# A change to a kernel

A Trainium2 kernel in Tile. Each change is traced through the code before it is run; then its result is given, and at the end why.

## The inputs

The reference program's inputs, by name, type and shape:

~~~text
x: float32 [8, 512, 256]
ctx_1024: float32 [8, 64, 256]
mask_BxSxS2_ik1: int32 [8, 512, 64]
L0_attn_W_q: float32 [256, 256]
L0_attn_W_k: float32 [256, 256]
L0_attn_W_v: float32 [256, 256]
L0_attn_W_o: float32 [256, 256]
L0_attn_W_down_kv: float32 [256, 64]
L0_attn_W_up_k: float32 [64, 256]
L0_attn_W_up_v: float32 [64, 256]
L0_ffn_W_exp: float32 [256, 1024]
L0_ffn_b_exp: float32 [1024]
L0_ffn_up_weights: float32 [10, 512, 2, 2]
L0_ffn_up_bias: float32 [1024]
L0_ffn_down_weights: float32 [10, 512, 2, 2]
L0_ffn_W_con: float32 [1024, 256]
L0_ffn_b_con: float32 [256]
L0_ffn_down_bias: float32 [256]
L1_attn_wq: float32 [1024, 256]
L1_attn_w_kv_down: float32 [128, 256]
L1_attn_w_k_up: float32 [1024, 128]
L1_attn_w_v_up: float32 [1024, 128]
L1_attn_wo: float32 [256, 1024]
L1_xattn_Wq1: float32 [256, 512]
L1_xattn_Wk1: float32 [256, 512]
L1_xattn_Wv1: float32 [256, 512]
L1_xattn_Wk2: float32 [256, 512]
L1_xattn_Wv2: float32 [256, 512]
L1_xattn_Wo: float32 [512, 256]
L1_xattn_bo: float32 [256]
L1_ffn_gamma: float32 [256]
L1_ffn_beta: float32 [256]
L1_ffn_router_w: float32 [8, 256]
L1_ffn_W1: float32 [8, 256, 1024]
L1_ffn_W2: float32 [8, 1024, 256]
~~~

## The kernel

This version passes the check below. Parts that the changes do not touch are left out, as marked.

~~~python
from contextlib import ExitStack, contextmanager
from functools import partial
import numpy as np
import concourse.bass as bass
import concourse.tile as tile
from concourse import mybir
from concourse._compat import with_exitstack
from concourse.masks import make_identity
F32 = mybir.dt.float32
I32 = mybir.dt.int32
AF = mybir.ActivationFunctionType
ALU = mybir.AluOpType
AX = mybir.AxisListType
PSUM = bass.MemoryType.PSUM
P = 128
S = 512
D = 256
S2 = 64
NT = S // P
KC = D // P
NEG = -1.0e30
LN_EPS = 1e-5
SLOT = 2048
BLK = 256
def _pipeline(units, stages, later=None, pieces=1):
    units = list(units)
    for step in range(len(units) + len(stages) - 1):
        for k, stage in enumerate(stages):
            if 0 <= step - k < len(units):
                stage(*units[step - k])
        for _ in range(pieces):
            if later:
                later.pop(0)()
    while later:
        later.pop(0)()
@with_exitstack
def decoder_kernel(ctx: ExitStack, tc: tile.TileContext, a: dict, out: bass.AP):
    nc = tc.nc
    NB = a["x"].shape[0]
    NE = a["mo_w1"].shape[0]
    REGION = NB * S
    NBLK = 2 * REGION // BLK + NE - 1
    ROW = D + NE + 1
    pe, act, dve, pool, sp = nc.tensor, nc.scalar, nc.vector, nc.gpsimd, nc.sync
    const = ctx.enter_context(tc.tile_pool(name="const", bufs=1))
    ring = ctx.enter_context(tc.tile_pool(name="ring", bufs=8))
    work = ctx.enter_context(tc.tile_pool(name="work", bufs=2))
    pp = {}
    @contextmanager
    def psum(name, s, t, o):
        with (
            tc.tile_pool(name=f"ps_s{name}", bufs=s, space=PSUM) as pp["s"],
            tc.tile_pool(name=f"ps_t{name}", bufs=t, space=PSUM) as pp["t"],
            tc.tile_pool(name=f"ps_o{name}", bufs=o, space=PSUM) as pp["o"],
        ):
            yield
    def phase(name):
        return tc.tile_pool(name=name, bufs=2, side="right", reuse_waits="tile")
    def slot(name):
        return ring.tile([P, SLOT], F32, tag="slot", name=name)
    def s_tile(name):
        return pp["s"].tile([P, 2, 512], F32, tag="s", name=name)
    def t_tile(name):
        return pp["t"].tile([P, 4, P], F32, tag="t", name=name)
    def o_tile(name):
        return pp["o"].tile([P, 512], F32, tag="o", name=name)
    n_evac = [0]
    def evac(dst, src):
        n_evac[0] += 1
        if n_evac[0] % 2:
            dve.tensor_copy(dst, src)
        else:
            act.copy(dst, src)
    ident = const.tile([P, P], F32, name="ident")
    make_identity(nc, ident)
    mhalf = const.tile([P, NT], F32, name="mhalf")
    pool.memset(mhalf, -0.5)
    one = const.tile([1, 1], F32, name="one")
    pool.memset(one, 1.0)
    row16 = const.tile([P, 4], F32, name="row16")
# ... lines 81 to 84 left out
    aug = const.tile([P, 1], F32, name="aug")
    dve.tensor_reduce(aug, row16, AX.X, ALU.add)
    noaug = const.tile([P, 1], F32, name="noaug")
    dve.tensor_scalar(noaug, aug, -1.0, 1.0, ALU.mult, ALU.add)
    xs = [const.tile([P, NT, D], F32, name=f"x{b}") for b in range(NB)]
    def load_x(b):
        sp.dma_start(out=xs[b], in_=a["x"][b].rearrange("(i p) d -> p i d", p=P))
    load_x(0)
    def rows(w):
        return w.rearrange("(c p) n -> p c n", p=P)
    w0 = slot("w0")
# ... lines 96 to 104 left out
    wo0 = const.tile([P, KC, D], F32, name="wo0")
    decay = slot("decay").rearrange("p (i n) -> p i n", i=NT)
    sp.dma_start(out=wkT, in_=rows(a["l0_wkT"]))
    sp.dma_start(out=wvT, in_=rows(a["l0_wvT"]))
    sp.dma_start(out=wdown, in_=rows(a["l0_wdown"]))
    sp.dma_start(out=wq0, in_=rows(a["l0_wq"]))
    sp.dma_start(out=wupk, in_=a["l0_wupk"])
    sp.dma_start(out=wupv, in_=a["l0_wupv"])
    sp.dma_start(out=fall, in_=a["decay"][0].partition_broadcast(P))
    sp.dma_start(out=rise, in_=a["decay"][S - 1].partition_broadcast(P))
# ... lines 115 to 117 left out
    sp.dma_start(out=decay, in_=a["decay"].rearrange("(i p) n -> p i n", p=P))
    sp.dma_start(out=wo0, in_=rows(a["l0_wo"]))
    for b in range(1, NB):
        load_x(b)
    wup = slot("wup").rearrange("p (c n) -> p c n", c=KC)
    wdnT = slot("wdnT").rearrange("p (c n) -> p c n", c=KC)
    sp.dma_start(out=wup, in_=rows(a["ff_wexp"]))
    sp.dma_start(out=wdnT, in_=rows(a["ff_wconT"]))
    upb = const.tile([P, 8], F32, name="upb")
    sp.dma_start(out=upb, in_=a["ff_upb"].rearrange("(c p) -> p c", p=P))
    dnb = const.tile([P, D], F32, name="dnb")
    dnb2 = work.tile([P, D], F32, tag="r", name="dnb2", bufs=1)
    sp.dma_start(out=dnb, in_=a["ff_bcon"].partition_broadcast(P))
    sp.dma_start(out=dnb2, in_=a["ff_dbias"].partition_broadcast(P))
    pool.tensor_tensor(dnb, dnb, dnb2, ALU.add)
    bo1 = const.tile([P, D], F32, name="bo1")
    sp.dma_start(out=bo1, in_=a["xa_bo"].partition_broadcast(P))
    ctxT = const.tile([P, KC, NB * S2], F32, name="ctxT")
    sp.dma_start(out=ctxT, in_=rows(a["ctxT"]))
    small = const.tile([P, 16], F32, name="small")
    sp.dma_start(out=small, in_=a["small"])
    hmask, rev = small[:, 0:8], small[:, 8:16]
    def transposed(dst, src, width=D):
        for c in range(width // P):
            t = t_tile("tT")
            for i in range(NT):
                pe.transpose(t[:, i, :], src[:, i, c * P : (c + 1) * P], ident)
            evac(dst[:, c, :], t.rearrange("p i n -> p (i n)"))
    def x_transposed(b):
        xT = work.tile([P, KC, S], F32, tag="xT", name="xT")
        transposed(xT, xs[b])
        return xT
    def normed(dst, r, on_act=False):
        st = work.tile([P, NT, 6], F32, tag="st", name="st")
        mv = work.tile([P, NT, 2], F32, tag="mv", name="mv")
        ve = work.tile([P, NT], F32, tag="ve", name="ve")
        rs = work.tile([P, NT], F32, tag="rs", name="rs")
# ... lines 155 to 168 left out
    def r_tile():
        return work.tile([P, NT, D], F32, tag="r", name="r", bufs=1)
# ... lines 171 to 192 left out
    def p_tile(n=S, bufs=3):
        return ph.tile([P, 2, n], F32, tag="p", name="p", bufs=bufs)
    def pt_tile():
        return ph.tile([P, 2, NT, P], F32, tag="pt", name="pt")
    def col(name, n):
        return work.tile([P, n], F32, tag=name, name=name, bufs=4)
# ... lines 199 to 219 left out
    def probs_transposed(p, pt, n):
        for j in range(2):
            t = t_tile("tP")
            for k in range(n):
                pe.transpose(t[:, k, :], p[:, j, k * P : (k + 1) * P], ident)
            evac(pt[:, j, 0:n, :], t[:, 0:n, :])
    def butterfly_ops(bfly, bias_row, ahead=4):
        def in_turn(*operands):
            tc.keep_in_program_order(pool.tensor_tensor(*operands))
        def coef(name, k, at, rows_):
            w = bfly.tile([P, 512], F32, tag="coef", name="coef", bufs=ahead + 1)
            sp.dma_start(out=w[0:rows_], in_=a[name][k, at].partition_broadcast(rows_))
            return w
        def stage(name, k, ys, cross):
# ... lines 234 to 236 left out
            for y, rows_, n in ys:
                v = y.rearrange("p c (k two s) -> p c k two s", two=2, s=stride)
                va, vb = [[v[:, c, :, j, :] for c in range(n)] for j in range(2)]
                def temp(name):
                    t = bfly.tile([P, KC, 512], F32, tag=name, name=name, bufs=1)
                    return [t[0:rows_, c].rearrange("p (k s) -> p k s", s=stride) for c in range(n)]
                def scaled_by(dst, src, w, rows_=rows_):
                    in_turn(dst, src, w[0:rows_].rearrange("p (k s) -> p k s", s=stride), ALU.mult)
# ... lines 245 to 251 left out
        def stages():
            row = bias_row.unsqueeze(1)
            for k in range(10):
                yield from stage("ff_upw", k, ((wup, P, KC), (row, 1, 1)), (1, 2))
            for k in reversed(range(10)):
                yield from stage("ff_dnw", k, ((wdnT, P, KC),), (2, 1))
# ... lines 258 to 272 left out
    def qk_tiles():
        q = ph.tile([P, S], F32, tag="q", name="q")
        k = ph.tile([P, S], F32, tag="k", name="k")
        return q, k
    def l0_prepare(b):
        def turn(c):
            if c == 0:
                live["xT", b] = work.tile([P, KC, S], F32, tag="xT", name="xT")
            t = t_tile("tT")
            for i in range(NT):
                pe.transpose(t[:, i, :], xs[b][:, i, c * P : (c + 1) * P], ident)
            act.copy(live["xT", b][:, c, :], t.rearrange("p i n -> p (i n)"))
        def latent():
            xT = live["xT", b]
            latT = work.tile([P, S], F32, tag="lat", name="lat")
            o = t_tile("o_lat").rearrange("p i n -> p (i n)")
            for k in range(KC):
                pe.matmul(o[0:64, :], lhsT=wlat[:, k, :], rhs=xT[:, k, :], start=(k == 0), stop=(k == KC - 1))
            act.copy(latT[0:64, :], o[0:64, :])
            live["lat", b] = latT
        def values():
# ... lines 294 to 308 left out
            live["att", b] = work.tile([P, NT, D], F32, tag="att", name="att")
        return [partial(turn, 0), partial(turn, 1), latent, values]
    def l0_project(b, g):
        xT, latT = live["xT", b], live["lat", b]
        q, k = qk_tiles()
        s = s_tile("s_qk")
        for c in range(KC):
            pe.matmul(s[:, 0, :], lhsT=wq0[:, c, g * P : (g + 1) * P], rhs=xT[:, c, :], start=(c == 0), stop=(c == KC - 1))
        pe.matmul(s[:, 1, :], lhsT=wupk[:, g * P : (g + 1) * P], rhs=latT[0:64, :], start=True, stop=True)
        act.copy(q, s[:, 0, :])
        act.activation(k, s[:, 1, :], AF.Identity, bias=aug)
        live["qk", b, g] = q, k
        live["mx", b, g] = col("mx", 16).rearrange("p (i j) -> p i j", i=NT)
        live["diag", b, g] = diags[g % 2]
    def l0_maxima(b, g, i):
        q, k = live["qk", b, g]
        mx = live["mx", b, g]
        for pair in range(2):
            s = s_tile("s_sc")
            for j in range(2):
                h = 32 * (2 * pair + j)
                pe.matmul(
                    s[:, j, :], lhsT=q[h : h + 32, i * P : (i + 1) * P], rhs=k[h : h + 32, :], start=True, stop=True
                )
            for j in range(2):
                h = 2 * pair + j
                dve.tensor_tensor_reduce(
                    out=scored[:, h, :],
                    in0=s[:, j, :],
                    in1=decay[:, i, :],
                    scale=1.0,
                    scalar=-3.0e38,
                    op0=ALU.mult,
                    op1=ALU.max,
                    accum_out=mx[:, i, h : h + 1],
                )
        dve.tensor_tensor(
            live["diag", b, g][:, i],
            scored[:, :, i * P : (i + 1) * P],
            mx[:, i, :].unsqueeze(2).to_broadcast([P, 4, P]),
            ALU.subtract,
        )
    def l0_shift(b, g):
        q, k = live.pop(("qk", b, g))
        mx = live.pop(("mx", b, g))
        dve.tensor_reduce(
            mneg.rearrange("p i (j r) -> p i j r", r=32)[:, :, :, 16], mx.unsqueeze(3), AX.X, ALU.max, negate=True
        )
        t = t_tile("tM")
        for i in range(NT):
            pe.transpose(t[:, i, :], mneg[:, i, :], ident)
        dve.tensor_tensor(q, q, t.rearrange("p i n -> p (i n)"), ALU.add)
        made = []
        for name, x, tab in (("kr", k, rise), ("kf", k, fall), ("qf", q, fall), ("qr", q, rise)):
            t = ph.tile([P, S], F32, tag=name, name=name)
            pool.tensor_tensor(t, x, tab, ALU.mult)
            made.append(t)
        live["st", b, g] = made
    def l0_probs(b, g, kt):
        kr, kf, qf, qr = live["st", b, g]
        diag = live["diag", b, g]
        keys = slice(kt * P, (kt + 1) * P)
        s2 = [s_tile("s_st") for _ in range(2)]
        heads = [(s2[h // 2][:, h % 2, :], h, slice(32 * h, 32 * h + 32)) for h in range(4)]
        if kt > 0:
            for s, h, r in heads:
                pe.matmul(s[:, 0 : kt * P], lhsT=kf[r, keys], rhs=qr[r, 0 : kt * P], start=True, stop=True)
        if kt < NT - 1:
            for s, h, r in heads:
                pe.matmul(s[:, (kt + 1) * P : S], lhsT=kr[r, keys], rhs=qf[r, (kt + 1) * P : S], start=True, stop=True)
        for s, h, r in heads:
            pe.transpose(s[:, keys], diag[:, kt, h, :], ident)
        pts = []
        for s in s2:
            pt = ph.tile([P, 2, S], F32, tag="pt", name="pt", bufs=3)
            act.activation(pt, s, AF.Exp, scale=1.0 / 16.0)
            pts.append(pt)
        live["pt", b, g, kt] = pts
    def l0_values(b, g, kt):
        pts = live.pop(("pt", b, g, kt))
        if kt == 0:
            live["o", b, g] = o_tile("o_pv")
        v, o = vaug[b % 2], live["o", b, g]
        for h in range(4):
            n = (4 * g + h) * 17
            pe.matmul(
                o[32 * h : 32 * h + 32, :],
                lhsT=v[:, kt, n : n + 32],
                rhs=pts[h // 2][:, h % 2, :],
                start=(kt == 0),
                stop=(kt == NT - 1),
            )
        if kt == NT - 1:
            oT = ph.tile([P, S], F32, tag="oT", name="oT", bufs=1)
            act.copy(oT, live.pop(("o", b, g)))
            live["oT", b, g] = oT
            del live["st", b, g], live["diag", b, g]
    def l0_finish(b, g):
        oT, att = live.pop(("oT", b, g)), live["att", b]
        t = t_tile("tO")
        for i in range(NT):
            pe.transpose(t[:, i, :], oT[:, i * P : (i + 1) * P], ident)
        t = t.rearrange("p i (h n) -> p i h n", n=32)
        rsum = col("rsum", 16).rearrange("p (i h) -> p i h", i=NT)
        dve.reciprocal(rsum, t[:, :, :, 16])
        dve.tensor_tensor(
            att[:, :, g * 64 : (g + 1) * 64].rearrange("p i (h n) -> p i h n", h=4),
            t[:, :, :, 0:16],
            rsum.unsqueeze(3).to_broadcast([P, NT, 4, 16]),
            ALU.mult,
        )
    def l0_output(b):
        aT = ph.tile([P, KC, S], F32, tag="aT", name="aT", bufs=1)
        r = r_tile()
        def turn(c):
            t = t_tile("tT")
            for i in range(NT):
                pe.transpose(t[:, i, :], live["att", b][:, i, c * P : (c + 1) * P], ident)
            act.copy(aT[:, c, :], t.rearrange("p i n -> p (i n)"))
        def product(i2):
            o = t_tile("o_out").rearrange("p (j i) n -> p j (i n)", j=2)
            for j in range(2):
                i = 2 * i2 + j
                for c in range(KC):
                    pe.matmul(
                        o[:, j, :], lhsT=aT[:, c, i * P : (i + 1) * P], rhs=wo0[:, c, :], start=(c == 0), stop=(c == KC - 1)
                    )
            dve.tensor_tensor(r[:, 2 * i2 : 2 * i2 + 2, :], o, xs[b][:, 2 * i2 : 2 * i2 + 2, :], ALU.add)
            if i2 == 1:
                normed(xs[b], r, on_act=True)
        return [partial(turn, 0), partial(turn, 1), partial(product, 0), partial(product, 1)]
    with tc.tile_pool(name="bfly", bufs=1, side="right") as bfly, phase("l0_self") as ph, psum("a", 3, 1, 1):
        vaug = [ph.tile([P, NT, 288], F32, name=f"vaug{n}", bufs=1) for n in range(2)]
        mneg = ph.tile([P, NT, P], F32, name="mneg", bufs=1)
        pool.memset(mneg, 0.0)
        for n in range(2):
            pool.memset(vaug[n], 1.0)
        scored = slot("scored").rearrange("p (h n) -> p h n", h=4)
        diags = [slot(f"diag{i}").rearrange("p (i h n) -> p i h n", i=NT, h=4) for i in range(2)]
        dve.tensor_tensor(wkT, wkT, wvT, ALU.add)
        o = o_tile("o_wlat")
        for c in range(KC):
            for k in range(KC):
                pe.matmul(
                    o[:, c * 64 : (c + 1) * 64],
                    lhsT=wkT[:, k, c * P : (c + 1) * P],
                    rhs=wdown[:, k, :],
                    start=(k == 0),
                    stop=(k == KC - 1),
                )
        dve.tensor_copy(wlat.rearrange("p c n -> p (c n)"), o[:, 0 : KC * 64])
        bias_row = bfly.tile([1, 1024], F32, name="bias_row")
        sp.dma_start(out=bias_row, in_=a["ff_bexp"].rearrange("(o n) -> o n", o=1))
        butterfly = butterfly_ops(bfly, bias_row)
        units = [(b, g) for b in range(NB) for g in range(4)]
        later = []
        for piece in l0_prepare(0):
            piece()
        for u in units[:2]:
            l0_project(*u)
        for u in units[:2]:
            for i in range(NT):
                l0_maxima(*u, i)
            if u == units[0]:
                l0_shift(*u)
        for n, (b, g) in enumerate(units):
            ahead2 = units[n + 2] if n + 2 < len(units) else None
            if g == 0 and b + 1 < NB:
                later.extend(l0_prepare(b + 1))
            for kt in range(NT):
                if kt == 0 and ahead2:
                    l0_project(*ahead2)
                l0_probs(b, g, kt)
                if kt:
                    if ahead2:
                        l0_maxima(*ahead2, kt)
                    l0_values(b, g, kt - 1)
                else:
                    if n:
                        l0_values(*units[n - 1], NT - 1)
                    if ahead2:
                        l0_maxima(*ahead2, kt)
                if kt == 1 and n + 1 < len(units):
                    l0_shift(*units[n + 1])
                if kt == 2 and n:
                    l0_finish(*units[n - 1])
                    if g == 0:
                        later.extend(l0_output(b - 1))
                if later:
                    later.pop(0)()
                for _ in range(3 - kt % 2):
                    next(butterfly, None)
        l0_values(*units[-1], NT - 1)
        l0_finish(*units[-1])
        later.extend(l0_output(NB - 1))
        for piece in later:
            piece()
        for _ in butterfly:
            pass
        o = o_tile("o_bias")
        for f in range(8):
            pe.matmul(o[:, f : f + 1], lhsT=bias_row[0:1, f * P : (f + 1) * P], rhs=one, start=True, stop=True)
        dve.tensor_tensor(upb, o[:, 0:8], upb, ALU.add)
    ctx.enter_context(psum("b", 2, 2, 2))
    wqT = slot("wqT").rearrange("p (c n) -> p c n", c=KC)
    wqTp = slot("wqTp").rearrange("p (c n) -> p c n", c=KC)
    kd_ku = slot("kd_ku")
    wkdT = kd_ku[:, 0:256].rearrange("p (c n) -> p c n", c=KC)
    wkuT = kd_ku[:, 256:1280]
    kp_vu = slot("kp_vu")
    wkuTp, wvuT = kp_vu[:, 0:1024], kp_vu[:, 1024:2048]
    woT1 = slot("woT1").rearrange("p (c n) -> p c n", c=8)
    tabs = slot("tabs")
    cs = tabs[:, 0:1024].rearrange("p (t n) -> p t n", t=2)
    causal = tabs[:, 1024:1536]
    sp.dma_start(out=wqT, in_=rows(a["at_wqT"]))
    sp.dma_start(out=wkdT, in_=rows(a["at_wkdT"]))
    sp.dma_start(out=wkuT, in_=a["at_wkuT"])
    sp.dma_start(out=wvuT, in_=a["at_wvuT"])
    sp.dma_start(out=cs, in_=a["rope"].rearrange("t p n -> p t n"))
    sp.dma_start(out=causal, in_=a["causal"])
    sp.dma_start(out=woT1, in_=rows(a["at_woT"]))
    def nothing(*_):
        pass
    def l0x_pre(b, i):
        if i:
            return
        xT = x_transposed(b)
        bd = ph.tile([P, KC, 8, S2], F32, tag="bd", name="bd")
        for c in range(KC):
            pool.tensor_tensor(
                bd[:, c],
                ctxT[:, c, b * S2 : (b + 1) * S2].unsqueeze(1).to_broadcast([P, 8, S2]),
                hmask.unsqueeze(2).to_broadcast([P, 8, S2]),
                ALU.mult,
            )
        mi = ph.tile([P, NT, S2], I32, tag="mi", name="mi")
        sp.dma_start(out=mi, in_=a["mask"][b].rearrange("(i p) k -> p i k", p=P))
        bias = ph.tile([P, NT, S2], F32, tag="bias", name="bias")
        dve.tensor_scalar(bias, mi, 1.0, 1.0e9, ALU.subtract, ALU.mult)
        live["xT", b], live["bd", b], live["bias", b] = xT, bd, bias
    def l0x_scores(b, i):
        xT, bd, bias = live["xT", b], live["bd", b], live["bias", b]
        s = s_tile("s_xs")
        for c in range(KC):
            pe.matmul(
                s[:, c, :],
                lhsT=xT[:, c, i * P : (i + 1) * P],
                rhs=bd[:, c].rearrange("p h k -> p (h k)"),
                start=True,
                stop=True,
            )
        p = p_tile().rearrange("p j n -> p (j n)")[:, 0:1024].rearrange("p (h k) -> p h k", h=16)
        mx, sums = col("mx16", 16), col("sums16", 16)
        dve.scalar_tensor_tensor(
            p,
            s.rearrange("p c (h k) -> p (c h) k", k=S2),
            0.25,
            bias[:, i, :].unsqueeze(1).to_broadcast([P, 16, S2]),
            ALU.mult,
            ALU.add,
        )
        dve.tensor_reduce(mx, p, AX.X, ALU.max)
        dve.tensor_tensor(p, p, mx.unsqueeze(2).to_broadcast([P, 16, S2]), ALU.subtract)
        act.activation(p, p, AF.Exp)
        dve.tensor_reduce(sums, p, AX.X, ALU.add)
        live["p", b, i] = p, sums
    def l0x_transposes(b, i):
        p, sums = live.pop(("p", b, i))
        pf = p.rearrange("p h k -> p (h k)")
        pt = pt_tile().rearrange("p j k n -> p (j k) n")
        for c in range(2):
            t = t_tile("tP")
            for h in range(4):
                pe.transpose(t[:, h, :], pf[:, (4 * c + h) * P : (4 * c + h + 1) * P], ident)
            evac(pt[:, 4 * c : 4 * c + 4, :], t)
        live["pt", b, i] = pt, sums
    def l0x_values(b, i):
        pt, sums = live.pop(("pt", b, i))
        o = o_tile("o_xpv")
        for h in range(8):
            pe.matmul(o[:, h * 32 : (h + 1) * 32], lhsT=pt[:, h, :], rhs=v2[:, b, h, :], start=True, stop=True)
        rsum = col("rsum16", 16)
        dve.reciprocal(rsum, sums)
        if i == 0:
            live["r", b] = ph.tile([P, NT, D], F32, tag="rx", name="rx", bufs=1)
        r = live["r", b]
        dve.tensor_tensor(
            r[:, i, :].rearrange("p (h n) -> p h n", h=16),
            o[:, 0:D].rearrange("p (h n) -> p h n", h=16),
            rsum.unsqueeze(2).to_broadcast([P, 16, 16]),
            ALU.mult,
        )
        pool.tensor_tensor(r[:, i, :], r[:, i, :], xs[b][:, i, :], ALU.add)
        if i == NT - 1:
            normed(xs[b], r)
            behind.extend(([nothing] if b == 0 else []) + [nothing] + ffn(b))
    behind = []
    def half_swapped(dst, src):
        d = dst.rearrange("p (h two n) -> p h two n", two=2, n=32)
        s = src.rearrange("p (h two n) -> p h two n", two=2, n=32)
        for j in range(2):
            pool.tensor_copy(d[:, :, j, :], s[:, :, 1 - j, :])
    for c in range(KC):
        half_swapped(wqTp[:, c, :], wqT[:, c, :])
    half_swapped(wkuTp, wkuT)
    def big_tile(name, bufs=1):
        return ph.tile([P, 8, S], F32, tag="big", name=name, bufs=bufs)
    def ffn(b):
        def start():
            live["xT", b] = x_transposed(b)
        def up(f2):
            xT = live["xT", b]
            s = s_tile("s_h")
            for j in range(2):
                f = 2 * f2 + j
                for c in range(KC):
                    pe.matmul(
                        s[:, j, :],
                        lhsT=wup[:, c, f * P : (f + 1) * P],
                        rhs=xT[:, c, :],
                        start=(c == 0),
                        stop=(c == KC - 1),
                    )
            g = ph.tile([P, 2, S], F32, tag="g", name="g", bufs=6)
            for j in range(2):
                f = 2 * f2 + j
                act.activation(g[:, j, :], s[:, j, :], AF.Gelu, bias=upb[:, f : f + 1])
            live["g", b, f2] = g
        def down(i2):
            if i2 == 0:
                xb = work.tile([P, NT, D], F32, tag="att", name="xb")
                pool.tensor_tensor(xb, xs[b], dnb.unsqueeze(1).to_broadcast([P, NT, D]), ALU.add)
                live["down", b] = xb, r_tile()
            xb, r = live["down", b]
            o = o_tile("o_out").rearrange("p (i n) -> p i n", i=2)
            for j in range(2):
                i = 2 * i2 + j
                for f in range(8):
                    pe.matmul(
                        o[:, j, :],
                        lhsT=live["g", b, f // 2][:, f % 2, i * P : (i + 1) * P],
                        rhs=wdn[:, f, :],
                        start=(f == 0),
                        stop=(f == 7),
                    )
            dve.tensor_tensor(r[:, 2 * i2 : 2 * i2 + 2, :], o, xb[:, 2 * i2 : 2 * i2 + 2, :], ALU.add)
            if i2 == NT // 2 - 1:
                normed(xs[b], r)
        return [start] + [partial(up, f2) for f2 in range(4)] + [partial(down, i2) for i2 in range(2)]
    with phase("l0_context_ffn") as ph:
        v2 = ph.tile([P, NB, 8, 32], F32, tag="v2", name="v2", bufs=1)
        pool.memset(v2, 0.0)
        for b in range(NB):
            for j in range(2):
                sp.dma_start(
                    out=v2[64 * j : 64 * (j + 1), b, :, 16 * j : 16 * (j + 1)],
                    in_=a["ctx"][b * S2 : (b + 1) * S2, :].rearrange("k (h two n) -> k h two n", two=2, n=16)[:, :, j, :],
                )
        wdn = ph.tile([P, 8, D], F32, tag="wdn", name="wdn", bufs=1)
        for f in range(0, 8, 2):
            t = t_tile("tW")
            for j in range(4):
                pe.transpose(t[:, j, :], wdnT[:, j % 2, (f + j // 2) * P : (f + j // 2 + 1) * P], ident)
            evac(wdn[:, f : f + 2, :].rearrange("p f n -> p (f n)"), t.rearrange("p j n -> p (j n)"))
        _pipeline(
            [(b, i) for b in range(NB) for i in range(NT)],
            [l0x_pre, l0x_scores, l0x_transposes, l0x_values],
            behind,
            pieces=2,
        )
    def big_tile(name, bufs=1):
        return ph.tile([P, 8, S], F32, tag="big", name=name, bufs=bufs)
    dram = ctx.enter_context(tc.tile_pool(name="dram", bufs=1, space=bass.MemoryType.DRAM))
    rows_in = dram.tile([NE * REGION, ROW], F32, name="rows_in")
    total = dram.tile([NB * S + P, D], F32, name="total")
    keep = ctx.enter_context(tc.tile_pool(name="routing", bufs=1))
    inumbers = keep.tile([P, NB * NT + NE], I32, name="inumbers")
    numbers = keep.tile([P, NB * NT + NE], F32, name="numbers")
    tokens_at = keep.tile([P, NB * NT + 1], F32, name="tokens_at")
    pool.iota(inumbers[:, 0 : NB * NT + 1], pattern=[[P, NB * NT + 1]], base=0, channel_multiplier=1)
    dve.tensor_copy(tokens_at, inumbers[:, 0 : NB * NT + 1])
    zero = keep.tile([P, ROW], F32, name="zero")
    pool.memset(zero, 0.0)
    dve.tensor_copy(zero[:, D + NE : D + NE + 1], tokens_at[:, NB * NT : NB * NT + 1])
    fills = rows_in.rearrange("(n r p) d -> n p r d", p=P, r=NT)
    for n in range(NE * REGION // (NT * P)):
        sp.dma_start(out=fills[n], in_=zero.unsqueeze(1).to_broadcast([P, NT, ROW]))
    def roped(dst, s):
        ab = ph.tile([P, 2, S], F32, tag="rope", name="rope")
        dve.tensor_tensor(ab, s, cs, ALU.mult)
        pool.tensor_tensor(dst, ab[:, 0, :], ab[:, 1, :], ALU.add)
    def l1_pre(b, c, i):
        if i:
            return
        if c == 0:
            xT = x_transposed(b)
            latT = work.tile([P, S], F32, tag="lat", name="lat")
            o = o_tile("o_lat")
            for k in range(KC):
                pe.matmul(o, lhsT=wkdT[:, k, :], rhs=xT[:, k, :], start=(k == 0), stop=(k == KC - 1))
            evac(latT, o)
            live["xT", b], live["lat", b] = xT, latT
        xT, latT = live["xT", b], live["lat", b]
        cols = slice(c * P, (c + 1) * P)
        q, k = qk_tiles()
        s = s_tile("s_q")
        for j, w in enumerate((wqT, wqTp)):
            for kc in range(KC):
                pe.matmul(s[:, j, :], lhsT=w[:, kc, cols], rhs=xT[:, kc, :], start=(kc == 0), stop=(kc == KC - 1))
        roped(q, s)
        s = s_tile("s_k")
        for j, w in enumerate((wkuT, wkuTp)):
            pe.matmul(s[:, j, :], lhsT=w[:, cols], rhs=latT, start=True, stop=True)
        roped(k, s)
        t = t_tile("t_v")
        for j in range(NT):
            pe.matmul(t[:, j, :], lhsT=latT[:, j * P : (j + 1) * P], rhs=wvuT[:, cols], start=True, stop=True)
        v = ph.tile([P, NT, P], F32, tag="vc", name="vc")
        act.copy(v, t)
        live["qkv", b, c] = q, k, v
    def scaled(p, sums, n):
        rsum = col("rsum", 4)
        dve.reciprocal(rsum[:, 0:2], sums[:, 0:2])
        for j in range(2):
            dve.tensor_scalar(p[:, j, 0:n], p[:, j, 0:n], rsum[:, j : j + 1], None, ALU.mult)
    put_off = []
    def l1_scores(b, c, i):
        q, k, _ = live["qkv", b, c]
        n = (i + 1) * P
        s = s_tile("s_sc")
        for j in range(2):
            h = 64 * j
            pe.matmul(
                s[:, j, 0:n], lhsT=q[h : h + 64, i * P : (i + 1) * P], rhs=k[h : h + 64, 0:n], start=True, stop=True
            )
        p = p_tile(bufs=4)
        sums = col("sums", 4)
        masked_softmax(s, p, causal[:, S - n : S], n, 1.0 / 8.0, (ALU.add, ALU.max), sums, 0)
        scaled(p, sums, n)
        live["p", b, c, i] = p
    def l1_transposes(b, c, i):
        pt = pt_tile()
        probs_transposed(live.pop(("p", b, c, i)), pt, i + 1)
        live["pt", b, c, i] = pt
    def out_tile(b, c, i):
        if i == 0:
            live["o", b, c] = o_tile("o_pv")
        return live["o", b, c][:, i * P : (i + 1) * P]
    def out_done(b, c, w, n, plus, then=None):
        if c == 0:
            live["aT", b] = big_tile("aT")
        aT = live["aT", b]
        evac(aT[:, c, :], live.pop(("o", b, c)))
        if c == n - 1:
            project_and_norm(b, aT, w, n, plus(), put_off)
            if then:
                then(b)
    def l1_values(b, c, i):
        pt = live.pop(("pt", b, c, i))
        _, _, v = live["qkv", b, c]
        o = out_tile(b, c, i)
        for k in range(i + 1):
            for j in range(2):
                pe.matmul(
                    o[64 * j : 64 * (j + 1)],
                    lhsT=v[:, k, 64 * j : 64 * (j + 1)],
                    rhs=pt[:, j, k, :],
                    start=(k == 0),
                    stop=(k == i),
                )
        if i == NT - 1:
            out_done(b, c, woT1, 8, lambda: xs[b])
    with phase("l1_self") as ph:
        _pipeline(
            [(b, c, i) for b in range(NB) for c in range(8) for i in range(NT)],
            [l1_pre, l1_scores, nothing, l1_transposes, l1_values],
            put_off,
        )
    q1_k1 = slot("q1_k1")
    v1_k2 = slot("v1_k2")
    v2_o = slot("v2_o")
    wq1 = q1_k1[:, 0:1024].rearrange("p (c n) -> p c n", c=KC)
    wk1 = q1_k1[:, 1024:2048].rearrange("p (c n) -> p c n", c=KC)
    wv1 = v1_k2[:, 0:1024].rearrange("p (c n) -> p c n", c=KC)
    wk2 = v1_k2[:, 1024:2048].rearrange("p (c n) -> p c n", c=KC)
    wv2 = v2_o[:, 0:1024].rearrange("p (c n) -> p c n", c=KC)
    wo1 = v2_o[:, 1024:2048].rearrange("p (c n) -> p c n", c=4)
    for dst, name in ((wk2, "xa_wk2"), (wv2, "xa_wv2"), (wq1, "xa_wq1"), (wk1, "xa_wk1"), (wv1, "xa_wv1"), (wo1, "xa_wo")):
        sp.dma_start(out=dst, in_=rows(a[name]))
    NC2 = NB * S2
    k2 = slot("k2").rearrange("p (c n) -> p c n", c=4)
    for c in range(4):
        o = o_tile("o_k2")
        for kc in range(KC):
            pe.matmul(
                o[:, 0:NC2],
                lhsT=wk2[:, kc, c * P : (c + 1) * P],
                rhs=ctxT[:, kc, :],
                start=(kc == 0),
                stop=(kc == KC - 1),
            )
        evac(k2[:, c, 0:NC2], o[:, 0:NC2])
    def l1x_pre(b, c, i):
        if i:
            return
        if c == 0:
            xT = x_transposed(b)
            o = o_tile("o_v2")
            for kc in range(KC):
                pe.matmul(
                    o[0:S2, :], lhsT=ctxT[:, kc, b * S2 : (b + 1) * S2], rhs=wv2[:, kc, :], start=(kc == 0), stop=(kc == KC - 1)
                )
            vx = work.tile([P, S], F32, tag="lat", name="vx")
            evac(vx[0:S2, :], o[0:S2, :])
            live["xT", b], live["vx", b] = xT, vx
        xT = live["xT", b]
        cols = slice(c * P, (c + 1) * P)
        q, k = qk_tiles()
        s = s_tile("s_qk")
        for j, w in enumerate((wq1, wk1)):
            for kc in range(KC):
                pe.matmul(s[:, j, :], lhsT=w[:, kc, cols], rhs=xT[:, kc, :], start=(kc == 0), stop=(kc == KC - 1))
        act.mul(q, s[:, 0, :], 0.125)
        dve.tensor_copy(k, s[:, 1, :])
        t = t_tile("t_v")
        for j in range(NT):
            for kc in range(KC):
                pe.matmul(
                    t[:, j, :],
                    lhsT=xT[:, kc, j * P : (j + 1) * P],
                    rhs=wv1[:, kc, cols],
                    start=(kc == 0),
                    stop=(kc == KC - 1),
                )
        v = ph.tile([P, NT, P], F32, tag="vc", name="vc")
        act.copy(v, t)
        live["qkv", b, c] = q, k, v
    def l1x_scores(b, c, i):
        q, k, _ = live["qkv", b, c]
        p = p_tile(S + S2, bufs=4)
        sums = col("sums", 4)
        nm = col("nm", 2)
        for j in range(2):
            h = 64 * j
            lhsT = q[h : h + 64, i * P : (i + 1) * P]
            s = s_tile("s_sc").rearrange("p t n -> p (t n)")
            pe.matmul(s[:, 0:S], lhsT=lhsT, rhs=k[h : h + 64, :], start=True, stop=True)
            pe.matmul(s[:, S : S + S2], lhsT=lhsT, rhs=k2[h : h + 64, c, b * S2 : (b + 1) * S2], start=True, stop=True)
            dve.tensor_reduce(nm[:, j : j + 1], s[:, 0 : S + S2], AX.X, ALU.max, negate=True)
            act.activation(
                p[:, j, :], s[:, 0 : S + S2], AF.Exp, bias=nm[:, j : j + 1], accum_out=sums[:, j : j + 1]
            )
        scaled(p, sums, S + S2)
        live["p", b, c, i] = p
    def l1x_transposes(b, c, i):
        p = live.pop(("p", b, c, i))
        pt = pt_tile()
        probs_transposed(p, pt, NT)
        t = t_tile("tP2")
        for j in range(2):
            pe.transpose(t[0:S2, j, :], p[:, j, S : S + S2], ident)
        pt2 = ph.tile([P, 2, P], F32, tag="pt2", name="pt2")
        evac(pt2[0:S2], t[0:S2, 0:2, :])
        live["pt", b, c, i] = pt, pt2
    def l1x_values(b, c, i):
# ... lines 875 to 890 left out
        def plus():
            xb = work.tile([P, NT, D], F32, tag="att", name="xb")
            pool.tensor_tensor(xb, xs[b], bo1.unsqueeze(1).to_broadcast([P, NT, D]), ALU.add)
            return xb
        if i == NT - 1:
            out_done(b, c, wo1, 4, plus, routed)
    gb = keep.tile([P, 2, KC], F32, name="gb")
    sp.dma_start(out=gb[:, 0, :], in_=a["mo_gamma"].rearrange("(c p) -> p c", p=P))
    sp.dma_start(out=gb[:, 1, :], in_=a["mo_beta"].rearrange("(c p) -> p c", p=P))
    rw = keep.tile([P, KC, NE], F32, name="rw")
    sp.dma_start(out=rw, in_=rows(a["mo_rwT"]))
    ones = keep.tile([P, P], F32, name="ones")
    under = keep.tile([P, P], F32, name="under")
# ... lines 904 to 907 left out
    steps = keep.tile([P, REGION // BLK], F32, name="steps")
    region = keep.tile([P, NE], F32, name="region")
    count = keep.tile([P, NE], F32, name="count")
# ... lines 911 to 916 left out
    def e_tile(name):
        return work.tile([P, NT, NE], F32, tag=name, name=name, bufs=1)
    def e_col(name):
        return work.tile([P, NT], F32, tag=name, name=name, bufs=1)
    def over_e(c):
        return c.unsqueeze(2).to_broadcast([P, NT, NE])
    def over_i(c):
        return c.unsqueeze(1).to_broadcast([P, NT, NE])
    def route_norm(b):
        z = keep.tile([P, NT, ROW], F32, tag="zr", name="z")
        normed(z[:, :, 0:D], xs[b])
        dve.tensor_scalar(xs[b], xs[b], 2.0, None, ALU.mult)
        sp.dma_start(out=total[b * S : (b + 1) * S, :].rearrange("(i p) d -> p i d", p=P), in_=xs[b])
        live["z", b] = z
    def route_transposes(b):
        z = live["z", b]
        xnT = work.tile([P, KC, S], F32, tag="xT", name="xnT")
# ... lines 934 to 982 left out
    def route_places(b):
# ... lines 984 to 996 left out
        for k in range(2):
            dve.tensor_tensor(hit, picks[k], rank, ALU.mult)
            dve.tensor_reduce(place, hit, AX.X, ALU.add)
            row = work.tile([P, NT], I32, tag=f"irow{k}", name="irow", bufs=2)
# ... lines 1001 to 1008 left out
    def routed(b):
        put_off.extend(partial(f, b) for f in (route_norm, route_transposes, route_picks, route_places))
# ... lines 1011 to 1017 left out
    def f_tile(name, shape):
        return ph.tile(shape, F32, name=name, bufs=1)
# ... lines 1020 to 1047 left out
    itab = ph.tile([1, 2, NBLK], I32, name="itab", bufs=1)
# ... lines 1049 to 1057 left out
    def moe_load(n):
        cells = ph.tile([1, 2], I32, tag="cells", name="cells", bufs=8)
        dve.tensor_copy(cells, itab[:, :, n])
        e = sp.value_load(cells[0:1, 0:1], min_val=0, max_val=NE - 1)
        m = sp.value_load(cells[0:1, 1:2], min_val=0, max_val=NE * REGION // BLK - 1)
        w1 = slot("we1").rearrange("p (c n) -> p c n", c=KC)
        w2 = slot("we2").rearrange("p (f n) -> p f n", f=8)
        xr = ph.tile([P, BLK // P, ROW], F32, tag="xr", name="xr", bufs=5)
        sp.dma_start(out=xr, in_=by_block[bass.ds(m, 1)].rearrange("o p i d -> p (o i) d"))
        sp.dma_start(out=w1, in_=a["mo_w1"][bass.ds(e, 1)].rearrange("o (c p) n -> p (o c) n", p=P))
        sp.dma_start(out=w2, in_=a["mo_w2"][bass.ds(e, 1)].rearrange("o (f p) n -> p (o f) n", p=P))
        live["load", n] = xr, w1, w2, cells
    def moe_pre(n):
        xr = live["load", n][0]
        xnT = ph.tile([P, KC, BLK], F32, tag="xnT", name="xnT")
# ... lines 1073 to 1084 left out
    def moe_up(n):
        _, w1, _, _ = live["load", n]
        xnT = live.pop(("xnT", n))
        h = ph.tile([P, 8, BLK], F32, tag="h", name="h")
# ... lines 1089 to 1102 left out
    def moe_down(n):
# ... lines 1104 to 1115 left out
        wt = ph.tile([P, BLK // P, NE], F32, tag="wt", name="wt", bufs=2)
        share = ph.tile([P, BLK // P], F32, tag="share", name="share", bufs=2)
        to = ph.tile([P, BLK // P], I32, tag="to", name="to", bufs=4)
# ... lines 1119 to 1125 left out
        y = ph.tile([P, BLK // P, D], F32, tag="y", name="y", bufs=3)
# ... lines 1127 to 1137 left out
    for b in range(NB):
        t = ph.tile([P, NT, D], F32, tag="last", name="last", bufs=4)
        sp.dma_start(out=t, in_=total[b * S : (b + 1) * S, :].rearrange("(i p) d -> p i d", p=P))
        y = ph.tile([P, NT, D], F32, tag="y_out", name="y_out", bufs=2)
        normed(y, t, on_act=True)
        sp.dma_start(out=out[b].rearrange("(i p) d -> p i d", p=P), in_=y)
def _shape_constants():
# ... lines 1145 to 1152 left out
    rope = np.stack([np.tile(cos.T, (2, 1)), np.tile(sin.T, (2, 1))])
    p = np.arange(P)
    causal = np.zeros((P, S), f)
    causal[:, S - P :] = np.where(p[None, :] > p[:, None], f(NEG), f(0.0))
    small = np.zeros((P, 16), f)
    small[:, 0:8] = p[:, None] // 16 == np.arange(8)[None, :]
    small[:, 8:16] = 8 - np.arange(8)
    return {"decay": decay, "rope": rope, "causal": causal, "small": small}
def _padded_heads(w):
    w = w.reshape(w.shape[0], -1, 16)
    return np.pad(w, ((0, 0), (0, 0), (0, 16))).reshape(w.shape[0], -1)
def _arrays(i):
    i = {k: np.asarray(v) for k, v in i.items()}
    ctx = i["ctx_1024"].reshape(-1, D)
    def maps(w):
        return w.transpose(0, 2, 3, 1).reshape(10, 4, 512)
    laid = {
# ... lines 1170 to 1187 left out
        "ff_dbias": i["L0_ffn_down_bias"],
        "at_wqT": i["L1_attn_wq"].T,
        "at_wkdT": i["L1_attn_w_kv_down"].T,
        "at_wkuT": i["L1_attn_w_k_up"].T,
        "at_wvuT": i["L1_attn_w_v_up"].T,
        "at_woT": i["L1_attn_wo"].T,
        "xa_wq1": i["L1_xattn_Wq1"],
        "xa_wk1": i["L1_xattn_Wk1"],
# ... lines 1196 to 1208 left out
def kernel(**inputs):
# ... lines 1210 to 1213 left out
    for name, v in _arrays(inputs).items():
        arrays[f"in_{name}"] = v
        args[name] = nc.dram_tensor(f"in_{name}", v.shape, mybir.dt.from_np(v.dtype), kind="ExternalInput").ap()
    out = nc.dram_tensor("out_0", arrays["in_x"].shape, F32, kind="ExternalOutput").ap()
# ... lines 1218 to 1222 left out
~~~

## The check

Each version is built for the chip and then run in the instruction-level simulator with its race detector on. The run must end, and the outputs must be finite and agree with the reference within bounds. A version can fail by a data race, a semaphore race, a deadlock, NaN or inf, wrong values, a read of memory that it has not written, or a refusal by the build. The simulator fills memory that was never written with NaN and refuses most reads of bytes that still belong to an earlier tile. Tile gives a tile its slot at its first write; tiles of one tag take their slots in the order in which the code first writes them, while other ready work may be reordered; a deadlock over slots is found when the kernel is built.

## Change 1, to the kernel above

~~~diff
--- before.py
+++ after.py
@@ -521,13 +521,14 @@
     tabs = slot("tabs")
     cs = tabs[:, 0:1024].rearrange("p (t n) -> p t n", t=2)
     causal = tabs[:, 1024:1536]
-    sp.dma_start(out=wqT, in_=rows(a["at_wqT"]))
-    sp.dma_start(out=wkdT, in_=rows(a["at_wkdT"]))
-    sp.dma_start(out=wkuT, in_=a["at_wkuT"])
-    sp.dma_start(out=wvuT, in_=a["at_wvuT"])
-    sp.dma_start(out=cs, in_=a["rope"].rearrange("t p n -> p t n"))
-    sp.dma_start(out=causal, in_=a["causal"])
-    sp.dma_start(out=woT1, in_=rows(a["at_woT"]))
+    def weights_of_layer_1():
+        sp.dma_start(out=wqT, in_=rows(a["at_wqT"]))
+        sp.dma_start(out=wkdT, in_=rows(a["at_wkdT"]))
+        sp.dma_start(out=wkuT, in_=a["at_wkuT"])
+        sp.dma_start(out=wvuT, in_=a["at_wvuT"])
+        sp.dma_start(out=cs, in_=a["rope"].rearrange("t p n -> p t n"))
+        sp.dma_start(out=causal, in_=a["causal"])
+        sp.dma_start(out=woT1, in_=rows(a["at_woT"]))
     def nothing(*_):
         pass
     def l0x_pre(b, i):
@@ -665,6 +666,7 @@
                     out=v2[64 * j : 64 * (j + 1), b, :, 16 * j : 16 * (j + 1)],
                     in_=a["ctx"][b * S2 : (b + 1) * S2, :].rearrange("k (h two n) -> k h two n", two=2, n=16)[:, :, j, :],
                 )
+        weights_of_layer_1()
         wdn = ph.tile([P, 8, D], F32, tag="wdn", name="wdn", bufs=1)
         for f in range(0, 8, 2):
             t = t_tile("tW")
~~~

### Trace

1. The diff, hunk by hunk.
- Hunk 1 (after `causal = tabs[:, 1024:1536]`): seven `sp.dma_start` calls move into the body of a new function `weights_of_layer_1()`. Destinations are `wqT`, `wkdT` and `wkuT` (both in `kd_ku`), `wvuT` (in `kp_vu`), `cs` and `causal` (in `tabs`), and `woT1`. All of these are `ring` tiles of tag `slot`, 8 slots of [128, 2048] F32. No shape or index changes.
- Hunk 2 (inside `with phase("l0_context_ffn") as ph:`): a call `weights_of_layer_1()` after the `v2` loads and before `wdn` is allocated. No PSUM bank, explicit semaphore or tag changes.

2. Names and scope. The function closes over `wqT`, `wkdT`, `wkuT`, `wvuT`, `cs`, `causal`, `woT1`, `a`, `sp` and `rows`. All are bound before the call, since the `slot(...)` lines stay above hunk 1. None is shown rebound before the call, as `wq1`, `wk1` and the others are different names. The DMAs are plain F32 copies from DRAM to SBUF on the SP queue, the same form as before, so each operand is legal. This closes on the binding lines themselves.

3. What stands between the old place and the new one? In order: `nothing`, `l0x_pre`, `l0x_scores`, `l0x_transposes`, `l0x_values` (definitions only), `behind = []`, `half_swapped` (a definition), and then statements that run at once:
`for c in range(KC): half_swapped(wqTp[:, c, :], wqT[:, c, :])`
`half_swapped(wkuTp, wkuT)`
Then `big_tile`, `ffn` (definitions), and the `with phase("l0_context_ffn")` block. So three calls of `half_swapped` are traced before the call added by hunk 2.

4. Those calls by hand. `half_swapped` issues `pool.tensor_copy(d[:, :, j, :], s[:, :, 1 - j, :])` for j = 0, 1.
- c = 0: source `wqT[:, 0, :]`, 1024 columns viewed as 16 groups of 2 by 32. j = 0 reads the second half of each group into the first half in `wqTp`; j = 1 reads the first half into the second. Together they read all of columns 0 to 1023 of the `wqT` tile.
- c = 1 (the last, KC = 2): the same for columns 1024 to 2047.
- Third call: source `wkuT = kd_ku[:, 256:1280]`, destination `wkuTp = kp_vu[:, 0:1024]`.
That makes six Pool copies, with every byte of `wqT` and 1024 columns of `kd_ku` as source.

5. Question: who writes `wqT` before the first of these reads? The tile is created by `wqT = slot("wqT")`, which writes nothing. The printed writer is `sp.dma_start(out=wqT, in_=rows(a["at_wqT"]))`, now in `weights_of_layer_1`, which is called only inside the phase block. In the old code this line preceded the copies and gave each a read-after-write dependency. Now no write of this tile stands before the copies in program order.

6. Question: could an earlier use of the same slot supply the values? An older `ring` tile may have filled those bytes (such as `scored`, `diag0`, `diag1` or `decay`), but under another tile, and with scores or decay rather than `at_wqT`. The tile `wqT` itself has no write, and a tile gets its slot only at its first write, so at the copy it does not even hold one. Nothing printed fills it.

7. Question: could the scheduler move the DMA in front of the copies? Dependencies come from the order of accesses in the code. With the read first, the pair copy then DMA is a write-after-read: the DMA must wait for the copy, the reverse of what is needed. Reordering of ready work may not invert that edge. So the read before write holds on every schedule.

8. `wkuT` the same way. `kd_ku` has two views, `wkdT` at columns 0 to 255 and `wkuT` at 256 to 1279, and both loads sit in the moved function. `half_swapped(wkuTp, wkuT)` therefore reads a second unwritten tile. `kp_vu` is different: its first write is now the Pool copy to `wkuTp`, columns 0 to 1023, and the later DMA to `wvuT` covers 1024 to 2047. These are disjoint, so the two writes of that tile do not conflict.

9. Remaining moved loads, in their uses. `cs` is read by `roped`, `causal` and `wvuT` by the layer-1 stages, `wkdT` by `l1_pre`, and `woT1` through `out_done(b, c, woT1, 8, ...)`. All of those run in `with phase("l1_self")`, after the phase with the call. These five loads still precede their reads in program order.

10. Slots. First writes used to run `wqT`, `kd_ku`, `kp_vu`, `tabs`, `woT1`, `wqTp`. Now `wqTp` and `kp_vu` come first, then `wqT`, `kd_ku`, `tabs`, `woT1`. That is still six tiles, with `wup` and `wdnT` live beside them: 6 + 2 = 8, equal to `bufs=8`. The earlier `scored` and `diags` have their last use in the `l0_self` block, and `wup` and `wdnT` are not needed to be released for these six. No slot cycle appears from the count itself.

11. DMA next to its neighbours. The `v2` loads and the seven weight loads sit on SP one after another and write disjoint bytes, so their relative completion is of no matter. The Trainium skill, on the DMA page, says that queue placement does not order dependent DMAs, but no DMA here reads what another one writes.

12. Consequence if the read went through: `wqTp` and `wkuTp` would carry NaN or leftover bytes into `s[:, 1, :]` of `l1_pre` and then into `q` and `k`. The read itself comes first, at the Pool copy, ahead of any NaN in an output or any wrong value.

13. Weighing. The certain fault is the read of `wqT` by `half_swapped` before its only load, followed by the same for `wkuT`. It holds on every schedule. A stop at build time over a tile read without a slot is conceivable, but no printed line shows such a check. The forecast is a failure by a read of memory that was not written or holds another tile's data.

Verdict before the run: it reads memory that it has not written, or goes out of bounds (chance of passing: 2 in 100).

### Result

The version failed with a data race.

~~~text
RaceCondition: Single-core race (core 0)
WRITE(scored_153) without proper synchronization with prior op READ(wqT_6437) which is Pool instruction #437, but this WRITE is only synchronized with Pool instructions through #424.
Prior Instruction I-6443 :  PL TensorCopy wait:S[PE_49]>=2664 out=[dt.float32@wqTp_6438_set:[[2048, 128], [64, 16], [1, 32]]] in=[dt.float32@wqT_6437_set+32:[[2048, 128], [64, 16], [1, 32]]] 
Current Instruction I-5989 : DVE TENSOR_TENSOR_REDUCE_MULT_MAX wait:S[PE_49]>=2678 out=[dt.float32@scored_153_set:[[2048, 128], [1, 512]], dt.float32@mx_5965_set:[[16, 128], [1, 1]]] in=[dt.float32@s_sc_5986_set:[[1024, 128], [1, 512]], dt.float32@decay_94_set:[[2048, 128], [1, 512]], -300000000000000000000000000000000000000, 1] isa_opcode=174 verify=True op_name=TENSOR_TENSOR_REDUCE_MULT_MAX rd1_en=True subdim=0 shape=CustomDveShape.TTSS imm2=0.0 row=1 perf_max=0 stateful=False 
~~~

## Trying a fix

Step 5 found it: the Pool copy reads `wqT` before its load. In the message that read is I-6443, Pool #437, on `wqT_6437`; it touches bytes that I-5989 writes for `scored_153`, synchronized only through #424. Step 8's `wkuT` needs the same repair: copies after the loads.

~~~diff
--- before.py
+++ after.py
@@ -611,7 +611,4 @@
         for j in range(2):
             pool.tensor_copy(d[:, :, j, :], s[:, :, 1 - j, :])
-    for c in range(KC):
-        half_swapped(wqTp[:, c, :], wqT[:, c, :])
-    half_swapped(wkuTp, wkuT)
     def big_tile(name, bufs=1):
         return ph.tile([P, 8, S], F32, tag="big", name=name, bufs=bufs)
@@ -668,4 +665,7 @@
                 )
         weights_of_layer_1()
+        for c in range(KC):
+            half_swapped(wqTp[:, c, :], wqT[:, c, :])
+        half_swapped(wkuTp, wkuT)
         wdn = ph.tile([P, 8, D], F32, tag="wdn", name="wdn", bufs=1)
         for f in range(0, 8, 2):
~~~

Each copy now follows the load of its source, so Tile gives it a read-after-write wait, and the slot belongs to a written tile. The first-write order returns to `wqT`, `kd_ku`, `kp_vu`, `tabs`, `woT1`, `wqTp`, with `wup` and `wdnT` beside them: eight slots. The remaining risk is a slot or queue cycle from the `v2` loads now ahead on SP; those wait for `pool.memset(v2, 0.0)` and layer 0 memory, so it looks small. Chance of passing: 93 in 100.

The patched version passed the check.

The pass confirms that the copies, placed behind the loads, no longer race and that no slot or queue cycle arises; the patched version was not run on a chip. It cures the fault and keeps all seven loads in the phase. It gives up the early place of the six Pool copies, which now stand behind `pool.memset(v2, 0.0)`. The `wqT` and `wkuT` copies moved in one run, so neither move is proven alone.

## Why change 1 failed

The deciding rule, from the check's text, is that a tile gets its slot at its first write. A read before that write has no load to wait for and, as the message shows here, did not wait for the tile that still used the slot. Before the change the loads stood above the copies, so each copy waited for its load, and the load for the slot.

A chip's results would be wrong by the code alone (not run): the swap copies bytes that are not `at_wqT`, and `l1_pre` multiplies by `wqTp`.

The trace in hindsight. Steps 3 to 5 found the faulty read, but the form of failure that the trace drew from step 6 was wrong. "at the copy it does not even hold one" was taken to mean only unwritten or leftover bytes. Not asked was what then orders the read against the slot's other users. Step 7 considered only the edge to the later DMA. Steps 12 and 13 carried that form into the forecast that the read itself would be the failure; the message has the copy only as the prior operation and stops at the later write to `scored`.

Step 10 set the older tiles aside with "have their last use in the `l0_self` block", treating code order as execution order. The printed code has `scored` in the same `slot` tag, DVE writing it throughout `l0_maxima`, and the copies on Pool. The check's statement that ready work may be reordered made a data race visible beforehand.

Step 8 rightly found the second such read, of `wkuT`. The patched version mends it too, since all the copies follow the loads. The slot count of 6 + 2 = 8 holds.

To carry over. When loads move into a function called later, check every reader between the old and new place; for a pooled tile read before its first write, also ask what orders that read against the other tiles sharing the slot.
